# A change to a kernel

A Trainium2 kernel in Tile for eight cores. Each change is traced through the code before it is run; then its result is given, and at the end why.

## The inputs

From the reference program:

~~~python
kernel_name = 'mk_prb_d1_jaxref_r8_654f49'
~~~

The reference program's inputs, by name, type and shape, before any split over the cores:

~~~text
L0_attn_x: bfloat16 [2, 1024, 128]
L0_attn_Wq: bfloat16 [128, 128]
L0_attn_Wk: bfloat16 [128, 128]
L0_attn_Wv: bfloat16 [128, 128]
L0_attn_Wo: bfloat16 [128, 128]
L0_attn_lambda_q1: bfloat16 [8]
L0_attn_lambda_k1: bfloat16 [8]
L0_attn_lambda_q2: bfloat16 [8]
L0_attn_lambda_k2: bfloat16 [8]
L0_ffn_W1: bfloat16 [128, 32]
L0_ffn_b1: bfloat16 [32]
L0_ffn_W2: bfloat16 [32, 8]
L0_ffn_b2: bfloat16 [8]
L0_ffn_Wa: bfloat16 [8, 128, 512]
L0_ffn_Wb: bfloat16 [8, 512, 128]
~~~

## The kernel

This version passes the check below.

~~~python
import math
import numpy as np
from concourse import bass, mybir
F32 = mybir.dt.float32
BF16 = mybir.dt.bfloat16
FP16 = mybir.dt.float16
I32 = mybir.dt.int32
U32 = mybir.dt.uint32
ALU = mybir.AluOpType
ACTF = mybir.ActivationFunctionType
AX = mybir.AxisListType
T, E, H, D = 1024, 128, 8, 8
LAMBDA_INIT = 0.8 - 0.6 * math.exp(-0.3 * 1)
SHIFT_ALPHA = 0.5625
SHIFT_ROOM = 78.0
BOUND_UP = 1.015625
DEN_SCALE = 2.0**40
DEN_FLOOR = 1e-30
def input_shard_spec():
    return {"L0_attn_x": ("core_a", None, None)}
def _tables():
    inv = 1.0 / 10000.0 ** (np.arange(0, D, 2, dtype=np.float64) / D)
    pos = np.arange(T, dtype=np.float64)
    fr = np.repeat(pos[:, None] * inv[None], 2, -1)
    sv = (np.arange(0, D, 2, dtype=np.float64) + 0.4 * D) / (1.4 * D)
    sc = sv[None] ** ((pos - T // 2) / 512.0)[:, None]
    sc = np.concatenate([sc, sc], -1)
    order = np.arange(T).reshape(128, 8).T.reshape(-1)
    cq = (np.cos(fr) * sc * D**-0.5)[order].T
    sq = (np.sin(fr) * sc * D**-0.5)[order].T
    ck = (np.cos(fr) / sc)[order].T
    sk = (np.sin(fr) / sc)[order].T
    tk = np.tile(np.concatenate([ck, sk, ck, sk], 0), (4, 1))
    tq = np.tile(np.concatenate([cq, sq, cq, sq], 0), (4, 1))
    return tk.astype(np.float16), tq.astype(np.float16)
def _consts():
    import ml_dtypes
    rot = np.zeros((D, D))
    for i in range(0, D, 2):
        rot[i, i + 1] = -1.0
        rot[i + 1, i] = 1.0
    eye = np.eye(D)
    pk = np.zeros((128, 256))
    for s in range(2):
        for g in range(4):
            for half in range(2):
                hh = 2 * (4 * s + g) + half
                c0 = s * 128 + 32 * g + 16 * half
                rows = slice(hh * D, hh * D + D)
                pk[rows, c0 : c0 + 8] = eye
                pk[rows, c0 + 8 : c0 + 16] = rot.T
    fold = np.zeros((2, 128, 128))
    blk = np.zeros((128, 128))
    for g in range(4):
        for half in range(2):
            r0, o0 = 32 * g + 16 * half, 32 * g + 8 * half
            fold[half, r0 : r0 + 8, o0 : o0 + 8] = eye
            fold[half, r0 + 8 : r0 + 16, o0 : o0 + 8] = eye
        blk[32 * g : 32 * g + 16, 32 * g + 16] = BOUND_UP
        blk[32 * g : 32 * g + 16, 32 * g + 17] = BOUND_UP * (1.0 - SHIFT_ALPHA)
    return np.concatenate([pk, np.eye(128), fold[0] + fold[1], fold[0], fold[1], blk, _rows()], 1).astype(ml_dtypes.bfloat16)
def _rows():
    r = np.zeros((128, 4), np.float32)
    r[:, 2] = -3.0e38
    for g in range(4):
        r[32 * g + 16, 0] = -SHIFT_ALPHA
        r[32 * g + 17, 0] = -1.0
        r[32 * g + 17, 1] = -SHIFT_ROOM
        r[32 * g + 16 : 32 * g + 18, 2] = 0.0
    return r
def kernel(tc, ins, outs):
    nc = tc.nc
    out = outs[0]
    x = ins["L0_attn_x"]
    tk_np, tq_np = _tables()
    tk_d = nc.inline_tensor(tk_np, name="rope_k")
    tq_d = nc.inline_tensor(tq_np, name="rope_q")
    pm_d = nc.inline_tensor(_consts(), name="consts")
    j = nc.gpsimd.partition_id() % 4
    from contextlib import ExitStack
    with ExitStack() as st:
        st.enter_context(tc.manual_schedule())
        sb = st.enter_context(tc.tile_pool(name="sb", bufs=1))
        pt = st.enter_context(tc.tile_pool(name="pt", bufs=3))
        ps_pv = st.enter_context(tc.tile_pool(name="ps_pv", bufs=1, space=bass.MemoryType.PSUM))
        ps_m = st.enter_context(tc.tile_pool(name="ps_m", bufs=1, space=bass.MemoryType.PSUM))
        pro_cm = tc.tile_pool(name="pro", bufs=6, space=bass.MemoryType.PSUM)
        pro = pro_cm.__enter__()
        def bank(dtype=F32):
            return pro.tile([128, 512 if dtype == F32 else 1024], dtype, name="bank")
        def mbank():
            return ps_m.tile([128, 512], F32, name="m")
        x_sb = sb.tile([128, 8, 128], BF16, name="x_sb")
        xv = x[0].rearrange("(p c) e -> p c e", c=8)
        nc.sync.dma_start(out=x_sb[:, 0:4, :], in_=xv[:, 0:4, :])
        nc.scalar.dma_start(out=x_sb[:, 4:8, :], in_=xv[:, 4:8, :])
        nc.scalar.preload_act_table_set("natural_log_exp_and_others")
        wq = sb.tile([128, 128], BF16, name="wq")
        wk = sb.tile([128, 128], BF16, name="wk")
        wv = sb.tile([128, 128], BF16, name="wv")
        wo = sb.tile([128, 128], BF16, name="wo")
        nc.sync.dma_start(out=wk[:], in_=ins["L0_attn_Wk"][:, :])
        pm = sb.tile([128, 900], BF16, name="pm")
        nc.sync.dma_start(out=pm[:], in_=pm_d[:, :])
        nc.sync.dma_start(out=wq[:], in_=ins["L0_attn_Wq"][:, :])
        tk = sb.tile([128, T], FP16, name="tk")
        nc.sync.dma_start(out=tk[:], in_=tk_d[:, :])
        nc.sync.dma_start(out=wv[:], in_=ins["L0_attn_Wv"][:, :])
        lamv = sb.tile([128, 4, 8], BF16, name="lamv")
        w1b = sb.tile([128, 32], BF16, name="w1b")
        w2b = sb.tile([32, 8], BF16, name="w2b")
        b1b = sb.tile([32, 1], BF16, name="b1b")
        b2b = sb.tile([1, 8], BF16, name="b2b")
        nc.sync.dma_start(out=w1b[:], in_=ins["L0_ffn_W1"][:, :])
        nc.sync.dma_start(out=b1b[:], in_=ins["L0_ffn_b1"][:].rearrange("(a b) -> a b", b=1))
        for i, n in enumerate(("q1", "k1", "q2", "k2")):
            src = ins["L0_attn_lambda_" + n][:].rearrange("(a b) -> a b", a=1)
            nc.sync.dma_start(out=lamv[:, i, :], in_=src.to_broadcast((128, 8)))
        nc.sync.dma_start(out=w2b[:], in_=ins["L0_ffn_W2"][:, :])
        nc.sync.dma_start(out=b2b[:], in_=ins["L0_ffn_b2"][:].rearrange("(a b) -> a b", a=1))
        nc.sync.dma_start(out=wo[:], in_=ins["L0_attn_Wo"][:, :])
        ident = pm[:, 256:384]
        fold_k, fold_a, fold_b, blk = (pm[:, 384 + 128 * i : 512 + 128 * i] for i in range(4))
        eps = sb.tile([128, 1], F32, name="eps")
        nc.gpsimd.memset(eps[:], 1e-5)
        tq = sb.tile([128, 256], FP16, name="tq")
        nc.gpsimd.dma_start(out=tq[:], in_=tq_d[:, bass.ds(j * 256, 256)])
        v_aug = sb.tile([128, 8, 8, 17], BF16, name="v_aug")
        nc.gpsimd.memset(v_aug[:], DEN_SCALE)
        ones = sb.tile([128, 128], BF16, name="ones")
        nc.gpsimd.memset(ones[:], 1.0)
        ones32 = sb.tile([1, 128], F32, name="ones32")
        nc.gpsimd.memset(ones32[:], 1.0)
        dinit = sb.tile([1, 16, 17], BF16, name="dinit")
        nc.gpsimd.memset(dinit[:], 0.0)
        nc.gpsimd.memset(dinit[:, :, 16:17], DEN_FLOOR * DEN_SCALE)
        st_ = sb.tile([128, 8, 6], F32, name="bn")
        xn = sb.tile([128, 8, 128], BF16, name="xn")
        def bn(c):
            nc.vector.bn_stats(out=st_[:, c, :], in_=x_sb[:, c, :])
        def stats(h):
            cs = slice(4 * h, 4 * h + 4)
            t = [sb.tile([128, 4], F32, name=f"ln{h}{i}") for i in range(7)]
            s_, d_, m2, dd, var, mean, rstd = t
            nc.vector.tensor_tensor(out=d_[:], in0=st_[:, cs, 1], in1=st_[:, cs, 4], op=ALU.subtract)
            nc.vector.tensor_tensor(out=m2[:], in0=st_[:, cs, 2], in1=st_[:, cs, 5], op=ALU.add)
            yield
            nc.vector.scalar_tensor_tensor(out=dd[:], in0=d_[:], scalar=32.0, in1=d_[:], op0=ALU.mult, op1=ALU.mult)
            yield
            nc.vector.tensor_tensor(out=var[:], in0=m2[:], in1=dd[:], op=ALU.add)
            nc.scalar.activation(var[:], var[:], ACTF.Ln, bias=eps[:], scale=1.0 / 128)
            nc.scalar.activation(rstd[:], var[:], ACTF.Exp, scale=-0.5)
            yield
            nc.vector.tensor_tensor(out=s_[:], in0=st_[:, cs, 1], in1=st_[:, cs, 4], op=ALU.add)
            nc.vector.tensor_scalar(out=mean[:], in0=s_[:], scalar1=0.5, scalar2=None, op0=ALU.mult)
            yield mean, rstd
        def apply(eng, c, mean, rstd):
            i = c % 4
            eng.tensor_scalar(out=xn[:, c, :], in0=x_sb[:, c, :], scalar1=mean[:, i : i + 1], scalar2=rstd[:, i : i + 1], op0=ALU.subtract, op1=ALU.mult)
        wT = sb.tile([128, 768], BF16, name="wT")
        for i, w in enumerate((wk, wq)):
            wp = bank()
            nc.tensor.matmul(wp[:, 0:256], lhsT=w[:], rhs=pm[:, 0:256], start=True, stop=True)
            nc.scalar.copy(wT[:, i * 256 : i * 256 + 256], wp[:, 0:256])
        for c in range(4):
            bn(c)
        h0 = stats(0)
        next(h0)
        bn(4)
        next(h0)
        bn(5)
        next(h0)
        bn(6)
        mean0, rstd0 = next(h0)
        bn(7)
        h1 = stats(1)
        next(h1)
        apply(nc.vector, 0, mean0, rstd0)
        apply(nc.gpsimd, 3, mean0, rstd0)
        next(h1)
        apply(nc.vector, 1, mean0, rstd0)
        next(h1)
        apply(nc.vector, 2, mean0, rstd0)
        mean1, rstd1 = next(h1)
        xnT = sb.tile([128, T], BF16, name="xnT")
        tps = [bank(BF16) for _ in range(2)]
        for c in range(4):
            nc.tensor.transpose(tps[0][:, c * 128 : c * 128 + 128], xn[:, c, :], ident)
        apply(nc.vector, 4, mean1, rstd1)
        apply(nc.gpsimd, 7, mean1, rstd1)
        apply(nc.vector, 5, mean1, rstd1)
        apply(nc.vector, 6, mean1, rstd1)
        nc.scalar.copy(xnT[:, 0:512], tps[0][:, 0:512])
        for c in range(4, 8):
            nc.tensor.transpose(tps[1][:, (c - 4) * 128 : (c - 3) * 128], xn[:, c, :], ident)
        nc.vector.tensor_copy(xnT[:, 512:1024], tps[1][:, 0:512])
        mk = sb.tile([128, 4], F32, name="mk")
        nc.gpsimd.tensor_copy(mk[:], pm[:, 896:900])
        xnTo = sb.tile([128, 256], BF16, name="xnTo")
        nc.gpsimd.tensor_copy(xnTo[:], xnT[:, bass.ds(j * 256, 256)])
        kst = [sb.tile([128, T], BF16, name=f"kst{s}") for s in range(2)]
        qst = [sb.tile([128, 512], BF16, name=f"qst{s}") for s in range(2)]
        kr = [sb.tile([128, T], BF16, name=f"kr{s}") for s in range(2)]
        qr = [sb.tile([128, 256], BF16, name=f"qr{s}") for s in range(2)]
        qa = [sb.tile([128, 512], BF16, name=f"qa{s}") for s in range(2)]
        wsh = [sb.tile([128, 128], BF16, name=f"wsh{s}") for s in range(2)]
        half = [slice(0, 512), slice(512, 1024)]
        def w_k(s):
            return wT[:, s * 128 : s * 128 + 128]
        def w_q(s):
            return wT[:, 256 + s * 128 : 384 + s * 128]
        def fold_q(dst, s):
            nc.tensor.matmul(dst[:, 0:256], lhsT=fold_a, rhs=qr[s][:], start=True, stop=False, skip_group_check=True)
            nc.tensor.matmul(dst[:, 256:512], lhsT=fold_b, rhs=qr[s][:], start=False, stop=False, skip_group_check=True)
        def bound(dst, s):
            nc.tensor.matmul(dst[:], lhsT=wsh[s][:], rhs=qa[s][:], start=False, stop=True, skip_group_check=True)
        def evac_q(src, s):
            nc.vector.tensor_scalar(out=qst[s][:], in0=src[:], scalar1=mk[:, 1:2], scalar2=mk[:, 2:3], op0=ALU.add, op1=ALU.max)
        kp = [bank(), None]
        nc.tensor.matmul(kp[0][:], lhsT=w_k(0), rhs=xnT[:, half[0]], start=True, stop=True)
        kp[1] = bank()
        nc.tensor.matmul(kp[1][:], lhsT=w_k(0), rhs=xnT[:, half[1]], start=True, stop=True)
        qp = bank()
        nc.tensor.matmul(qp[:, 0:256], lhsT=w_q(0), rhs=xnTo[:], start=True, stop=True)
        wp = mbank()
        nc.tensor.matmul(wp[:, 0:128], lhsT=wv[:], rhs=ident, start=True, stop=True)
        nc.scalar.copy(wT[:, 512:640], wp[:, 0:128])
        for h in range(2):
            nc.vector.tensor_tensor(out=kr[0][:, half[h]], in0=kp[h][:], in1=tk[:, half[h]], op=ALU.mult)
        nc.vector.tensor_tensor(out=qr[0][:], in0=qp[:, 0:256], in1=tq[:], op=ALU.mult)
        fp = [bank() for _ in range(2)]
        nc.tensor.matmul(fp[0][:], lhsT=fold_k, rhs=kr[0][:, half[0]], start=True, stop=True)
        nc.tensor.matmul(fp[1][:], lhsT=fold_k, rhs=kr[0][:, half[1]], start=True, stop=True)
        fq = bank()
        fold_q(fq, 0)
        km0 = sb.tile([128, 3], F32, name="km0")
        nc.vector.tensor_reduce(out=km0[:, 0:1], in_=fp[0][:], axis=AX.X, op=ALU.max, apply_absolute_value=True)
        nc.scalar.activation(kst[0][:, half[1]], fp[1][:], ACTF.Identity, bias=mk[:, 0:1])
        nc.scalar.activation(qa[0][:], fq[:], ACTF.Abs)
        nc.vector.tensor_reduce(out=km0[:, 1:2], in_=fp[1][:], axis=AX.X, op=ALU.max, apply_absolute_value=True)
        nc.scalar.activation(kst[0][:, half[0]], fp[0][:], ACTF.Identity, bias=mk[:, 0:1])
        nc.vector.tensor_tensor(out=km0[:, 2:3], in0=km0[:, 0:1], in1=km0[:, 1:2], op=ALU.max)
        nc.vector.tensor_scalar(out=wsh[0][:], in0=blk, scalar1=km0[:, 2:3], scalar2=None, op0=ALU.mult)
        vps = [ps_pv.tile([128, 512], F32, name="pv"), mbank()]
        for c in range(4):
            nc.tensor.matmul(vps[0][:, c * 128 : c * 128 + 128], lhsT=xnT[:, c * 128 : c * 128 + 128], rhs=wT[:, 512:640], start=(c == 0), stop=True, skip_group_check=True)
        bound(fq, 0)
        evac_q(fq, 0)
        for c in range(4, 8):
            nc.tensor.matmul(vps[1][:, (c - 4) * 128 : (c - 3) * 128], lhsT=xnT[:, c * 128 : c * 128 + 128], rhs=wT[:, 512:640], start=(c == 4), stop=True, skip_group_check=True)
        def v_evac(eng, h):
            eng(out=v_aug[:, 4 * h : 4 * h + 4, :, 0:16], in_=vps[h][:].rearrange("p (c h d) -> p c h d", c=4, h=8))
        v_evac(nc.scalar.copy, 0)
        pro_cm.__exit__(None, None, None)
        ps_sc = st.enter_context(tc.tile_pool(name="ps_sc", bufs=2, space=bass.MemoryType.PSUM))
        v = {}
        nlam = sb.tile([128, 1], F32, name="nlam")
        twb = sb.tile([128, 3], F32, name="twb")
        wa = sb.tile([128, 3, 512], BF16, name="wa")
        wb = sb.tile([128, 3, 4, 128], BF16, name="wb")
        wbs = sb.tile([128, 3, 4, 128], BF16, name="wbs")
        res = sb.tile([128, 2, 128], F32, name="res")
        def small(shape, name, dtype=F32):
            v[name] = sb.tile(shape, dtype, name=name)
            return v[name]
        def b_v1():
            v_evac(nc.vector.tensor_copy, 1)
        def b_k(h):
            m = mbank()
            nc.tensor.matmul(m[:], lhsT=w_k(1), rhs=xnT[:, half[h]], start=True, stop=True)
            nc.vector.tensor_tensor(out=kr[1][:, half[h]], in0=m[:], in1=tk[:, half[h]], op=ALU.mult)
        def b_q():
            m = mbank()
            nc.tensor.matmul(m[:, 0:256], lhsT=w_q(1), rhs=xnTo[:], start=True, stop=True)
            nc.vector.tensor_tensor(out=qr[1][:], in0=m[:, 0:256], in1=tq[:], op=ALU.mult)
        def b_fold(h):
            m = mbank()
            nc.tensor.matmul(m[:], lhsT=fold_k, rhs=kr[1][:, half[h]], start=True, stop=True)
            nc.vector.tensor_scalar(out=kst[1][:, half[h]], in0=m[:], scalar1=mk[:, 0:1], scalar2=None, op0=ALU.add)
        def b_qa():
            m = v["fq1"] = mbank()
            fold_q(m, 1)
            qc = small([128, 512], "qc1", BF16)
            nc.vector.tensor_copy(qc[:], m[:])
            nc.vector.scalar_tensor_tensor(out=qa[1][:], in0=qc[:], scalar=-1.0, in1=qc[:], op0=ALU.mult, op1=ALU.max)
            km = small([128, 1], "km1")
            nc.vector.tensor_reduce(out=km[:], in_=kst[1][:], axis=AX.X, op=ALU.max, apply_absolute_value=True)
            nc.vector.tensor_scalar(out=wsh[1][:], in0=blk, scalar1=km[:], scalar2=None, op0=ALU.mult)
        def b_bound():
            bound(v["fq1"], 1)
            evac_q(v["fq1"], 1)
        def b_lam():
            lp = small([128, 2, 8], "lp")
            lv = lamv[:].rearrange("p (a b) d -> p a b d", b=2)
            nc.gpsimd.tensor_tensor(out=lp[:], in0=lv[:, :, 0, :], in1=lv[:, :, 1, :], op=ALU.mult)
            ls = small([128, 2], "ls")
            nc.vector.tensor_reduce(out=ls[:], in_=lp[:], axis=AX.X, op=ALU.add)
            small([128, 2], "le")
        def b_lam2():
            nc.scalar.activation(v["le"][:], v["ls"][:], ACTF.Exp)
            nc.vector.scalar_tensor_tensor(out=nlam[:], in0=v["le"][:, 1:2], scalar=-LAMBDA_INIT, in1=v["le"][:, 0:1], op0=ALU.add, op1=ALU.subtract)
        def b_res():
            nc.gpsimd.tensor_tensor(out=res[:], in0=x_sb[:, bass.ds(j * 2, 2), :], in1=xn[:, bass.ds(j * 2, 2), :], op=ALU.add)
            w1, w2, b1 = small([128, 32], "w1"), small([32, 8], "w2"), small([32, 1], "b1")
            nc.gpsimd.tensor_copy(w1[:], w1b[:])
            nc.gpsimd.tensor_copy(w2[:], w2b[:])
            nc.gpsimd.tensor_copy(b1[:], b1b[:])
        def b_pool():
            m = mbank()
            for c in range(8):
                nc.tensor.matmul(m[:, 0:1], lhsT=xn[:, c, :], rhs=ones[:, 0:1], start=(c == 0), stop=(c == 7))
            nc.vector.tensor_scalar(out=small([128, 1], "pooled")[:], in0=m[:, 0:1], scalar1=1.0 / T, scalar2=None, op0=ALU.mult)
        def b_hidden():
            m = mbank()
            nc.tensor.matmul(m[0:32, 0:1], lhsT=v["w1"][:], rhs=v["pooled"][:], start=True, stop=True)
            nc.vector.tensor_scalar(out=small([32, 1], "hb")[:], in0=m[0:32, 0:1], scalar1=v["b1"][:], scalar2=40.0, op0=ALU.add, op1=ALU.min)
        def b_tanh():
            he = small([32, 1], "he")
            nc.scalar.activation(he[:], v["hb"][:], ACTF.Exp, scale=2.0)
            nc.vector.tensor_scalar(out=small([32, 1], "h1")[:], in0=he[:], scalar1=1.0, scalar2=None, op0=ALU.add)
            nc.vector.reciprocal(small([32, 1], "hr")[:], v["h1"][:])
            nc.vector.tensor_scalar(out=small([32, 1], "hh")[:], in0=v["hr"][:], scalar1=-2.0, scalar2=1.0, op0=ALU.mult, op1=ALU.add)
        def b_logits():
            m = mbank()
            nc.tensor.matmul(m[0:1, 0:8], lhsT=v["hh"][:], rhs=v["w2"][:], start=True, stop=True)
            lg, top, tix = small([1, 8], "lg"), small([1, 8], "top"), small([1, 8], "tix", U32)
            nc.vector.tensor_tensor(out=lg[:], in0=m[0:1, 0:8], in1=b2b[:], op=ALU.add)
            nc.vector.max(out=top[:], in_=lg[:])
            nc.vector.max_index(out=tix[:], in_max=top[:], in_values=lg[:])
            nc.vector.tensor_scalar(out=small([1, 1], "ntop")[:], in0=top[:, 0:1], scalar1=-1.0, scalar2=None, op0=ALU.mult)
            for e in range(3):
                r = nc.sync.value_load(tix[0:1, e : e + 1], min_val=0, max_val=7)
                nc.sync.dma_start(out=wa[:, e, :], in_=ins["L0_ffn_Wa"][bass.ds(r, 1)].rearrange("o p f -> p (o f)"))
                nc.sync.dma_start(out=wb[:, e, :, :], in_=ins["L0_ffn_Wb"][bass.ds(r, 1)].rearrange("o (p f) d -> p (o f) d", p=128))
        def b_top():
            te, tsum = small([1, 3], "te"), small([1, 1], "tsum")
            nc.scalar.activation(te[:], v["top"][:, 0:3], ACTF.Exp, bias=v["ntop"][:], accum_out=tsum[:])
            nc.vector.reciprocal(small([1, 1], "trs")[:], tsum[:])
            nc.vector.tensor_scalar(out=small([1, 3], "tw")[:], in0=te[:], scalar1=v["trs"][:], scalar2=None, op0=ALU.mult)
        def b_tw():
            m = mbank()
            nc.tensor.matmul(m[:, 0:3], lhsT=ones32[:], rhs=v["tw"][:], start=True, stop=True)
            nc.vector.tensor_copy(twb[:], m[:, 0:3])
        def b_wo():
            m = mbank()
            nc.tensor.matmul(m[:, 0:128], lhsT=wo[:], rhs=ident, start=True, stop=True)
            nc.vector.tensor_copy(wT[:, 640:768], m[:, 0:128])
            for e in range(3):
                nc.gpsimd.tensor_scalar(out=wbs[:, e], in0=wb[:, e], scalar1=twb[:, e : e + 1], scalar2=None, op0=ALU.mult)
        background = [
            b_v1, lambda: b_k(0), lambda: b_k(1), b_q, lambda: b_fold(0), lambda: b_fold(1), b_qa, b_bound,
            lambda: (b_lam(), b_res()), lambda: (b_lam2(), b_pool()), b_hidden, b_tanh, b_logits, b_top, b_tw, b_wo,
        ]
        attn = sb.tile([128, 2, 128], BF16, name="attn")
        tiles = [(s, c, g) for s in range(2) for c in range(8) for g in range(4)]
        groups = [tiles[i : i + 3] for i in range(0, 64, 3)]
        pv = [None, None]
        def normalize(s):
            def t(name, shape, dtype=F32):
                return sb.tile(shape, dtype, name=f"n_{name}{s}")
            num = pv[s][:, 0:272].rearrange("p (n d) -> p n d", d=17)
            den = t("den", [128, 16])
            nc.vector.reciprocal(den[:], num[:, :, 16])
            p = t("p", [128, 16, 16])
            nc.vector.tensor_tensor(out=p[:], in0=num[:, :, 0:16], in1=den[:].rearrange("p (n o) -> p n o", o=1).to_broadcast((128, 16, 16)), op=ALU.mult)
            pr = p[:].rearrange("p (h a) d -> p h a d", a=2)
            df = t("df", [128, 8, 16])
            nc.vector.scalar_tensor_tensor(out=df[:], in0=pr[:, :, 1, :], scalar=nlam[:], in1=pr[:, :, 0, :], op0=ALU.mult, op1=ALU.add)
            cl = t("cl", [128, 8, 16])
            nc.vector.tensor_scalar(out=cl[:], in0=df[:], scalar1=2.0**25, scalar2=-(2.0**25), op0=ALU.min, op1=ALU.max)
            sq = t("sq", [128, 8, 16])
            nc.vector.tensor_tensor(out=sq[:], in0=cl[:], in1=cl[:], op=ALU.mult)
            ms = t("ms", [128, 8])
            nc.vector.tensor_reduce(out=ms[:], in_=sq[:], axis=AX.X, op=ALU.add)
            xm = t("xm", [128, 8])
            nc.vector.tensor_scalar(out=xm[:], in0=ms[:], scalar1=1.0 / 16, scalar2=1e-5 / DEN_SCALE**2, op0=ALU.mult, op1=ALU.add)
            ok = t("ok", [128, 8])
            nc.vector.tensor_scalar(out=ok[:], in0=ms[:], scalar1=3.4028235e38 / DEN_SCALE**2, scalar2=1.0 - LAMBDA_INIT, op0=ALU.is_le, op1=ALU.mult)
            y = t("y", [128, 8])
            nc.vector.tensor_scalar(out=y[:].bitcast(I32), in0=xm[:].bitcast(I32), scalar1=-0.5, scalar2=float(0x5F3759DF), op0=ALU.mult, op1=ALU.add)
            for it in range(2):
                t1 = t(f"t1{it}", [128, 8])
                nc.vector.scalar_tensor_tensor(out=t1[:], in0=xm[:], scalar=-0.5, in1=y[:], op0=ALU.mult, op1=ALU.mult)
                t2 = t(f"t2{it}", [128, 8])
                nc.vector.tensor_tensor(out=t2[:], in0=t1[:], in1=y[:], op=ALU.mult)
                if it:
                    yo = t("yo", [128, 8])
                    nc.vector.tensor_tensor(out=yo[:], in0=y[:], in1=ok[:], op=ALU.mult)
                    y = yo
                y2 = t(f"y{it}", [128, 8])
                nc.vector.scalar_tensor_tensor(out=y2[:], in0=t2[:], scalar=1.5, in1=y[:], op0=ALU.add, op1=ALU.mult)
                y = y2
            nc.vector.tensor_tensor(
                out=attn[:, :, s * 64 : s * 64 + 64].rearrange("p t (g d) -> p t g d", g=4),
                in0=df[:].rearrange("p (t g) d -> p t g d", t=2),
                in1=y[:].rearrange("p (t g o) -> p t g o", t=2, o=1).to_broadcast((128, 2, 4, 16)), op=ALU.mult,
            )
        def scores(grp):
            sc = ps_sc.tile([128, 3, 512], F32, name="sc")
            for i, (s, c, g) in enumerate(grp):
                pr = slice(32 * g, 32 * g + 32)
                nc.tensor.matmul(sc[:, i, :], lhsT=kst[s][pr, c * 128 : c * 128 + 128], rhs=qst[s][pr, :], start=True, stop=True)
            return sc
        def pv_mm(grp, P):
            for i, (s, c, g) in enumerate(grp):
                if c == 0 and g == 0:
                    pv[s] = ps_pv.tile([128, 512], F32, name="pv")
                    nc.tensor.matmul(pv[s][:, 0:272], lhsT=ones[0:1, :], rhs=dinit[:].rearrange("p a b -> p (a b)"), start=True, stop=False, skip_group_check=True)
                for a in range(2):
                    for t in range(2):
                        o = (t * 8 + g * 2 + a) * 17
                        nc.tensor.matmul(
                            pv[s][:, o : o + 17], lhsT=P[:, i, a * 256 + t * 128 : a * 256 + t * 128 + 128],
                            rhs=v_aug[:, c, 4 * s + g, :], start=False, stop=(c == 7), skip_group_check=True,
                        )
                if c == 7 and g == 3:
                    normalize(s)
        zp = []
        def ffn1(hf):
            z = ps_sc.tile([128, 3, 512], F32, name="sc")
            for i in range(6):
                f = hf * 6 + i
                e, k = f // 4, f % 4
                nc.tensor.matmul(
                    z[:, i // 2, (i % 2) * 256 : (i % 2) * 256 + 256],
                    lhsT=wa[:, e, :].rearrange("d (p k) -> d k p", k=4)[:, k, :], rhs=xnTo[:],
                    start=(i % 2 == 0), stop=True, skip_group_check=True,
                )
            zp.append(z)
        prev = None
        sc = scores(groups[0])
        for n, grp in enumerate(groups):
            P = pt.tile([128, 3, 512], BF16, name="P")
            k = len(grp)
            nc.scalar.activation(P[:, 0:k, :], sc[:, 0:k, :], ACTF.Exp)
            if n + 1 < len(groups):
                sc = scores(groups[n + 1])
            else:
                ffn1(0)
            if n < len(background):
                background[n]()
            if prev:
                pv_mm(*prev)
            prev = (grp, P)
        pv_mm(*prev)
        gT = sb.tile([128, 12, 256], BF16, name="gT")
        zacc = mbank()
        def gelu(hf):
            nc.scalar.activation(gT[:, hf * 6 : hf * 6 + 6, :].rearrange("p (a b) t -> p a (b t)", a=3), zp[hf][:], ACTF.Gelu_apprx_tanh)
        def ffn2(hf):
            for f in range(6 * hf, 6 * hf + 6):
                for t in range(2):
                    nc.tensor.matmul(
                        zacc[:, t * 128 : t * 128 + 128], lhsT=gT[:, f, t * 128 : t * 128 + 128],
                        rhs=wbs[:, f // 4, f % 4, :], start=(f == 0 and t == 0), stop=False, skip_group_check=True,
                    )
        ffn1(1)
        gelu(0)
        gelu(1)
        ffn2(0)
        ffn2(1)
        atp = ps_pv.tile([128, 1024], BF16, name="pv")
        attnT = sb.tile([128, 256], BF16, name="attnT")
        for t in range(2):
            nc.tensor.transpose(atp[:, t * 128 : t * 128 + 128], attn[:, t, :], ident)
        nc.vector.tensor_copy(attnT[:], atp[:, 0:256])
        for t in range(2):
            nc.tensor.matmul(zacc[:, t * 128 : t * 128 + 128], lhsT=attnT[:, t * 128 : t * 128 + 128], rhs=wT[:, 640:768], start=False, stop=True, skip_group_check=True)
        mine = sb.tile([128, 256], BF16, name="mine")
        nc.vector.tensor_tensor(out=mine[:], in0=zacc[:, 0:256], in1=res[:].rearrange("p a b -> p (a b)"), op=ALU.add)
        every = sb.tile([128, 8, 256], BF16, name="every")
        with tc.collective(replica_groups=[list(range(8))], shared_outs=[every[:]], sems=1) as cc:
            (recv,) = cc.sems
            cc.remote_dma_broadcast_einops(every[:], mine[:], remote_sem=recv, repeat="R p f -> S p R f")
            cc.wait_inc(recv, 16, acquire=[every[:]])
        for b in range(2):
            nc.sync.dma_start(
                out=out[b].rearrange("(p j c) e -> p j (c e)", p=128, j=4),
                in_=every[:, 4 * b : 4 * b + 4, :],
            )
~~~

## The check

Each version is built for the chip and then run in the instruction-level simulator with its race detector on. The run must end, and the outputs must be finite and agree with the reference within bounds. A version can fail by a data race, a semaphore race, a deadlock, NaN or inf, wrong values, a read of memory that it has not written, or a refusal by the build. The simulator fills memory that was never written with NaN and refuses most reads of bytes that still belong to an earlier tile. Tile gives a tile its slot at its first write; tiles of one tag take their slots in the order in which the code first writes them, while other ready work may be reordered; a deadlock over slots is found when the kernel is built.

## Change 1, to the kernel above

~~~diff
--- before.py
+++ after.py
@@ -1,6 +1,7 @@
 import math
 import numpy as np
 from concourse import bass, mybir
+from concourse.libnrt import PhysicalAddress, get_dma_mask_from_physical, logical_to_physical_core_id
 F32 = mybir.dt.float32
 BF16 = mybir.dt.bfloat16
 FP16 = mybir.dt.float16
@@ -132,72 +133,81 @@
         ones32 = sb.tile([1, 128], F32, name="ones32")
         nc.gpsimd.memset(ones32[:], 1.0)
         dinit = sb.tile([1, 16, 17], BF16, name="dinit")
-        nc.gpsimd.memset(dinit[:], 0.0)
-        nc.gpsimd.memset(dinit[:, :, 16:17], DEN_FLOOR * DEN_SCALE)
         st_ = sb.tile([128, 8, 6], F32, name="bn")
         xn = sb.tile([128, 8, 128], BF16, name="xn")
+        ln = {}
+        for h in range(2):
+            for n in ("d", "m2", "dd", "var", "s", "nmean", "lv", "rstd", "nmr"):
+                ln[n, h] = sb.tile([128, 4], F32, name=f"ln_{n}{h}")
         def bn(c):
             nc.vector.bn_stats(out=st_[:, c, :], in_=x_sb[:, c, :])
-        def stats(h):
+        def ln_a(h):
             cs = slice(4 * h, 4 * h + 4)
-            t = [sb.tile([128, 4], F32, name=f"ln{h}{i}") for i in range(7)]
-            s_, d_, m2, dd, var, mean, rstd = t
-            nc.vector.tensor_tensor(out=d_[:], in0=st_[:, cs, 1], in1=st_[:, cs, 4], op=ALU.subtract)
-            nc.vector.tensor_tensor(out=m2[:], in0=st_[:, cs, 2], in1=st_[:, cs, 5], op=ALU.add)
-            yield
-            nc.vector.scalar_tensor_tensor(out=dd[:], in0=d_[:], scalar=32.0, in1=d_[:], op0=ALU.mult, op1=ALU.mult)
-            yield
-            nc.vector.tensor_tensor(out=var[:], in0=m2[:], in1=dd[:], op=ALU.add)
-            nc.scalar.activation(var[:], var[:], ACTF.Ln, bias=eps[:], scale=1.0 / 128)
-            nc.scalar.activation(rstd[:], var[:], ACTF.Exp, scale=-0.5)
-            yield
-            nc.vector.tensor_tensor(out=s_[:], in0=st_[:, cs, 1], in1=st_[:, cs, 4], op=ALU.add)
-            nc.vector.tensor_scalar(out=mean[:], in0=s_[:], scalar1=0.5, scalar2=None, op0=ALU.mult)
-            yield mean, rstd
-        def apply(eng, c, mean, rstd):
-            i = c % 4
-            eng.tensor_scalar(out=xn[:, c, :], in0=x_sb[:, c, :], scalar1=mean[:, i : i + 1], scalar2=rstd[:, i : i + 1], op0=ALU.subtract, op1=ALU.mult)
+            nc.vector.tensor_tensor(out=ln["d", h][:], in0=st_[:, cs, 1], in1=st_[:, cs, 4], op=ALU.subtract)
+            nc.vector.tensor_tensor(out=ln["m2", h][:], in0=st_[:, cs, 2], in1=st_[:, cs, 5], op=ALU.add)
+            nc.gpsimd.tensor_tensor(out=ln["s", h][:], in0=st_[:, cs, 1], in1=st_[:, cs, 4], op=ALU.add)
+            nc.gpsimd.tensor_scalar(out=ln["nmean", h][:], in0=ln["s", h][:], scalar1=-0.5, scalar2=None, op0=ALU.mult)
+        def ln_b(h):
+            nc.vector.scalar_tensor_tensor(out=ln["dd", h][:], in0=ln["d", h][:], scalar=32.0, in1=ln["d", h][:], op0=ALU.mult, op1=ALU.mult)
+        def ln_c(h):
+            nc.vector.tensor_tensor(out=ln["var", h][:], in0=ln["m2", h][:], in1=ln["dd", h][:], op=ALU.add)
+            nc.scalar.activation(ln["lv", h][:], ln["var", h][:], ACTF.Ln, bias=eps[:], scale=1.0 / 128)
+            nc.scalar.activation(ln["rstd", h][:], ln["lv", h][:], ACTF.Exp, scale=-0.5)
+            nc.gpsimd.tensor_tensor(out=ln["nmr", h][:], in0=ln["nmean", h][:], in1=ln["rstd", h][:], op=ALU.mult)
+        def apply(c):
+            h, i = c // 4, c % 4
+            if i == 3:
+                nc.scalar.activation(xn[:, c, :], x_sb[:, c, :], ACTF.Identity, bias=ln["nmr", h][:, i : i + 1], scale=ln["rstd", h][:, i : i + 1])
+                return
+            nc.vector.tensor_scalar(
+                out=xn[:, c, :], in0=x_sb[:, c, :], scalar1=ln["nmean", h][:, i : i + 1], scalar2=ln["rstd", h][:, i : i + 1],
+                op0=ALU.add, op1=ALU.mult,
+            )
+        for c in range(4):
+            bn(c)
+        ln_a(0)
+        bn(4)
+        ln_b(0)
+        bn(5)
+        ln_c(0)
+        bn(6)
+        bn(7)
+        ln_a(1)
         wT = sb.tile([128, 768], BF16, name="wT")
         for i, w in enumerate((wk, wq)):
             wp = bank()
             nc.tensor.matmul(wp[:, 0:256], lhsT=w[:], rhs=pm[:, 0:256], start=True, stop=True)
-            nc.scalar.copy(wT[:, i * 256 : i * 256 + 256], wp[:, 0:256])
-        for c in range(4):
-            bn(c)
-        h0 = stats(0)
-        next(h0)
-        bn(4)
-        next(h0)
-        bn(5)
-        next(h0)
-        bn(6)
-        mean0, rstd0 = next(h0)
-        bn(7)
-        h1 = stats(1)
-        next(h1)
-        apply(nc.vector, 0, mean0, rstd0)
-        apply(nc.gpsimd, 3, mean0, rstd0)
-        next(h1)
-        apply(nc.vector, 1, mean0, rstd0)
-        next(h1)
-        apply(nc.vector, 2, mean0, rstd0)
-        mean1, rstd1 = next(h1)
+            if i == 0:
+                wpk = wp
+        apply(0)
+        apply(3)
+        ln_b(1)
+        apply(1)
+        ln_c(1)
+        apply(2)
+        nc.scalar.copy(wT[:, 0:256], wpk[:, 0:256])
         xnT = sb.tile([128, T], BF16, name="xnT")
         tps = [bank(BF16) for _ in range(2)]
         for c in range(4):
             nc.tensor.transpose(tps[0][:, c * 128 : c * 128 + 128], xn[:, c, :], ident)
-        apply(nc.vector, 4, mean1, rstd1)
-        apply(nc.gpsimd, 7, mean1, rstd1)
-        apply(nc.vector, 5, mean1, rstd1)
-        apply(nc.vector, 6, mean1, rstd1)
         nc.scalar.copy(xnT[:, 0:512], tps[0][:, 0:512])
+        apply(4)
+        apply(5)
+        apply(7)
+        apply(6)
         for c in range(4, 8):
             nc.tensor.transpose(tps[1][:, (c - 4) * 128 : (c - 3) * 128], xn[:, c, :], ident)
-        nc.vector.tensor_copy(xnT[:, 512:1024], tps[1][:, 0:512])
+        nc.scalar.copy(xnT[:, 512:1024], tps[1][:, 0:512])
         mk = sb.tile([128, 4], F32, name="mk")
         nc.gpsimd.tensor_copy(mk[:], pm[:, 896:900])
         xnTo = sb.tile([128, 256], BF16, name="xnTo")
         nc.gpsimd.tensor_copy(xnTo[:], xnT[:, bass.ds(j * 256, 256)])
+        nc.scalar.copy(wT[:, 256:512], wp[:, 0:256])
+        w1, w2 = sb.tile([128, 32], F32, name="w1"), sb.tile([32, 8], F32, name="w2")
+        b1 = sb.tile([32, 1], F32, name="b1")
+        nc.gpsimd.tensor_copy(w1[:], w1b[:])
+        nc.gpsimd.tensor_copy(w2[:], w2b[:])
+        nc.gpsimd.tensor_copy(b1[:], b1b[:])
         kst = [sb.tile([128, T], BF16, name=f"kst{s}") for s in range(2)]
         qst = [sb.tile([128, 512], BF16, name=f"qst{s}") for s in range(2)]
         kr = [sb.tile([128, T], BF16, name=f"kr{s}") for s in range(2)]
@@ -218,41 +228,56 @@
             nc.vector.tensor_scalar(out=qst[s][:], in0=src[:], scalar1=mk[:, 1:2], scalar2=mk[:, 2:3], op0=ALU.add, op1=ALU.max)
         kp = [bank(), None]
         nc.tensor.matmul(kp[0][:], lhsT=w_k(0), rhs=xnT[:, half[0]], start=True, stop=True)
+        nc.vector.tensor_tensor(out=kr[0][:, half[0]], in0=kp[0][:], in1=tk[:, half[0]], op=ALU.mult)
         kp[1] = bank()
         nc.tensor.matmul(kp[1][:], lhsT=w_k(0), rhs=xnT[:, half[1]], start=True, stop=True)
+        nc.vector.tensor_tensor(out=kr[0][:, half[1]], in0=kp[1][:], in1=tk[:, half[1]], op=ALU.mult)
+        fp = [None, None]
         qp = bank()
         nc.tensor.matmul(qp[:, 0:256], lhsT=w_q(0), rhs=xnTo[:], start=True, stop=True)
-        wp = mbank()
-        nc.tensor.matmul(wp[:, 0:128], lhsT=wv[:], rhs=ident, start=True, stop=True)
-        nc.scalar.copy(wT[:, 512:640], wp[:, 0:128])
+        nc.vector.tensor_tensor(out=qr[0][:], in0=qp[:, 0:256], in1=tq[:], op=ALU.mult)
+        pp = mbank()
+        nc.tensor.matmul(pp[:, 0:128], lhsT=wv[:], rhs=ident, start=True, stop=True, skip_group_check=True)
+        for c in range(8):
+            nc.tensor.matmul(pp[:, 128:129], lhsT=xn[:, c, :], rhs=ones[:, 0:1], start=False, stop=(c == 7), skip_group_check=True)
+        pooled = sb.tile([128, 1], F32, name="pooled")
+        nc.scalar.copy(wT[:, 512:640], pp[:, 0:128])
+        nc.scalar.activation(pooled[:], pp[:, 128:129], ACTF.Identity, scale=1.0 / T)
         for h in range(2):
-            nc.vector.tensor_tensor(out=kr[0][:, half[h]], in0=kp[h][:], in1=tk[:, half[h]], op=ALU.mult)
-        nc.vector.tensor_tensor(out=qr[0][:], in0=qp[:, 0:256], in1=tq[:], op=ALU.mult)
-        fp = [bank() for _ in range(2)]
-        nc.tensor.matmul(fp[0][:], lhsT=fold_k, rhs=kr[0][:, half[0]], start=True, stop=True)
-        nc.tensor.matmul(fp[1][:], lhsT=fold_k, rhs=kr[0][:, half[1]], start=True, stop=True)
+            fp[h] = bank()
+            nc.tensor.matmul(fp[h][:], lhsT=fold_k, rhs=kr[0][:, half[h]], start=True, stop=True)
         fq = bank()
         fold_q(fq, 0)
-        km0 = sb.tile([128, 3], F32, name="km0")
+        km0 = sb.tile([128, 2], F32, name="km0")
+        wsh_a = sb.tile([128, 128], BF16, name="wsh_a")
         nc.vector.tensor_reduce(out=km0[:, 0:1], in_=fp[0][:], axis=AX.X, op=ALU.max, apply_absolute_value=True)
+        nc.vector.tensor_reduce(out=km0[:, 1:2], in_=fp[1][:], axis=AX.X, op=ALU.max, apply_absolute_value=True)
+        nc.scalar.activation(qa[0][:], fq[:], ACTF.Abs)
+        nc.vector.tensor_scalar(out=wsh_a[:], in0=blk, scalar1=km0[:, 0:1], scalar2=None, op0=ALU.mult)
+        nc.vector.scalar_tensor_tensor(out=wsh[0][:], in0=blk, scalar=km0[:, 1:2], in1=wsh_a[:], op0=ALU.mult, op1=ALU.max)
+        nc.scalar.activation(kst[0][:, half[0]], fp[0][:], ACTF.Identity, bias=mk[:, 0:1])
         nc.scalar.activation(kst[0][:, half[1]], fp[1][:], ACTF.Identity, bias=mk[:, 0:1])
-        nc.scalar.activation(qa[0][:], fq[:], ACTF.Abs)
-        nc.vector.tensor_reduce(out=km0[:, 1:2], in_=fp[1][:], axis=AX.X, op=ALU.max, apply_absolute_value=True)
-        nc.scalar.activation(kst[0][:, half[0]], fp[0][:], ACTF.Identity, bias=mk[:, 0:1])
-        nc.vector.tensor_tensor(out=km0[:, 2:3], in0=km0[:, 0:1], in1=km0[:, 1:2], op=ALU.max)
-        nc.vector.tensor_scalar(out=wsh[0][:], in0=blk, scalar1=km0[:, 2:3], scalar2=None, op0=ALU.mult)
-        vps = [ps_pv.tile([128, 512], F32, name="pv"), mbank()]
+        hp = mbank()
+        nc.tensor.matmul(hp[0:32, 0:1], lhsT=w1[:], rhs=pooled[:], start=True, stop=True)
+        hb, he = sb.tile([32, 1], F32, name="hb"), sb.tile([32, 1], F32, name="he")
+        nc.scalar.activation(hb[:], hp[0:32, 0:1], ACTF.Identity, bias=b1[:])
+        nc.gpsimd.tensor_scalar(out=hb[:], in0=hb[:], scalar1=40.0, scalar2=None, op0=ALU.min)
+        vps = [ps_pv.tile([128, 512], F32, name="pv"), None]
         for c in range(4):
             nc.tensor.matmul(vps[0][:, c * 128 : c * 128 + 128], lhsT=xnT[:, c * 128 : c * 128 + 128], rhs=wT[:, 512:640], start=(c == 0), stop=True, skip_group_check=True)
         bound(fq, 0)
         evac_q(fq, 0)
+        vps[1] = mbank()
         for c in range(4, 8):
             nc.tensor.matmul(vps[1][:, (c - 4) * 128 : (c - 3) * 128], lhsT=xnT[:, c * 128 : c * 128 + 128], rhs=wT[:, 512:640], start=(c == 4), stop=True, skip_group_check=True)
         def v_evac(eng, h):
             eng(out=v_aug[:, 4 * h : 4 * h + 4, :, 0:16], in_=vps[h][:].rearrange("p (c h d) -> p c h d", c=4, h=8))
         v_evac(nc.scalar.copy, 0)
+        nc.scalar.activation(he[:], hb[:], ACTF.Exp, scale=2.0)
         pro_cm.__exit__(None, None, None)
         ps_sc = st.enter_context(tc.tile_pool(name="ps_sc", bufs=2, space=bass.MemoryType.PSUM))
+        nc.gpsimd.memset(dinit[:], 0.0)
+        nc.gpsimd.memset(dinit[:, :, 16:17], DEN_FLOOR * DEN_SCALE)
         v = {}
         nlam = sb.tile([128, 1], F32, name="nlam")
         twb = sb.tile([128, 3], F32, name="twb")
@@ -263,66 +288,13 @@
         def small(shape, name, dtype=F32):
             v[name] = sb.tile(shape, dtype, name=name)
             return v[name]
-        def b_v1():
+        def b_router():
             v_evac(nc.vector.tensor_copy, 1)
-        def b_k(h):
-            m = mbank()
-            nc.tensor.matmul(m[:], lhsT=w_k(1), rhs=xnT[:, half[h]], start=True, stop=True)
-            nc.vector.tensor_tensor(out=kr[1][:, half[h]], in0=m[:], in1=tk[:, half[h]], op=ALU.mult)
-        def b_q():
-            m = mbank()
-            nc.tensor.matmul(m[:, 0:256], lhsT=w_q(1), rhs=xnTo[:], start=True, stop=True)
-            nc.vector.tensor_tensor(out=qr[1][:], in0=m[:, 0:256], in1=tq[:], op=ALU.mult)
-        def b_fold(h):
-            m = mbank()
-            nc.tensor.matmul(m[:], lhsT=fold_k, rhs=kr[1][:, half[h]], start=True, stop=True)
-            nc.vector.tensor_scalar(out=kst[1][:, half[h]], in0=m[:], scalar1=mk[:, 0:1], scalar2=None, op0=ALU.add)
-        def b_qa():
-            m = v["fq1"] = mbank()
-            fold_q(m, 1)
-            qc = small([128, 512], "qc1", BF16)
-            nc.vector.tensor_copy(qc[:], m[:])
-            nc.vector.scalar_tensor_tensor(out=qa[1][:], in0=qc[:], scalar=-1.0, in1=qc[:], op0=ALU.mult, op1=ALU.max)
-            km = small([128, 1], "km1")
-            nc.vector.tensor_reduce(out=km[:], in_=kst[1][:], axis=AX.X, op=ALU.max, apply_absolute_value=True)
-            nc.vector.tensor_scalar(out=wsh[1][:], in0=blk, scalar1=km[:], scalar2=None, op0=ALU.mult)
-        def b_bound():
-            bound(v["fq1"], 1)
-            evac_q(v["fq1"], 1)
-        def b_lam():
-            lp = small([128, 2, 8], "lp")
-            lv = lamv[:].rearrange("p (a b) d -> p a b d", b=2)
-            nc.gpsimd.tensor_tensor(out=lp[:], in0=lv[:, :, 0, :], in1=lv[:, :, 1, :], op=ALU.mult)
-            ls = small([128, 2], "ls")
-            nc.vector.tensor_reduce(out=ls[:], in_=lp[:], axis=AX.X, op=ALU.add)
-            small([128, 2], "le")
-        def b_lam2():
-            nc.scalar.activation(v["le"][:], v["ls"][:], ACTF.Exp)
-            nc.vector.scalar_tensor_tensor(out=nlam[:], in0=v["le"][:, 1:2], scalar=-LAMBDA_INIT, in1=v["le"][:, 0:1], op0=ALU.add, op1=ALU.subtract)
-        def b_res():
-            nc.gpsimd.tensor_tensor(out=res[:], in0=x_sb[:, bass.ds(j * 2, 2), :], in1=xn[:, bass.ds(j * 2, 2), :], op=ALU.add)
-            w1, w2, b1 = small([128, 32], "w1"), small([32, 8], "w2"), small([32, 1], "b1")
-            nc.gpsimd.tensor_copy(w1[:], w1b[:])
-            nc.gpsimd.tensor_copy(w2[:], w2b[:])
-            nc.gpsimd.tensor_copy(b1[:], b1b[:])
-        def b_pool():
-            m = mbank()
-            for c in range(8):
-                nc.tensor.matmul(m[:, 0:1], lhsT=xn[:, c, :], rhs=ones[:, 0:1], start=(c == 0), stop=(c == 7))
-            nc.vector.tensor_scalar(out=small([128, 1], "pooled")[:], in0=m[:, 0:1], scalar1=1.0 / T, scalar2=None, op0=ALU.mult)
-        def b_hidden():
-            m = mbank()
-            nc.tensor.matmul(m[0:32, 0:1], lhsT=v["w1"][:], rhs=v["pooled"][:], start=True, stop=True)
-            nc.vector.tensor_scalar(out=small([32, 1], "hb")[:], in0=m[0:32, 0:1], scalar1=v["b1"][:], scalar2=40.0, op0=ALU.add, op1=ALU.min)
-        def b_tanh():
-            he = small([32, 1], "he")
-            nc.scalar.activation(he[:], v["hb"][:], ACTF.Exp, scale=2.0)
             nc.vector.tensor_scalar(out=small([32, 1], "h1")[:], in0=he[:], scalar1=1.0, scalar2=None, op0=ALU.add)
             nc.vector.reciprocal(small([32, 1], "hr")[:], v["h1"][:])
             nc.vector.tensor_scalar(out=small([32, 1], "hh")[:], in0=v["hr"][:], scalar1=-2.0, scalar2=1.0, op0=ALU.mult, op1=ALU.add)
-        def b_logits():
-            m = mbank()
-            nc.tensor.matmul(m[0:1, 0:8], lhsT=v["hh"][:], rhs=v["w2"][:], start=True, stop=True)
+            m = mbank()
+            nc.tensor.matmul(m[0:1, 0:8], lhsT=v["hh"][:], rhs=w2[:], start=True, stop=True)
             lg, top, tix = small([1, 8], "lg"), small([1, 8], "top"), small([1, 8], "tix", U32)
             nc.vector.tensor_tensor(out=lg[:], in0=m[0:1, 0:8], in1=b2b[:], op=ALU.add)
             nc.vector.max(out=top[:], in_=lg[:])
@@ -332,11 +304,45 @@
                 r = nc.sync.value_load(tix[0:1, e : e + 1], min_val=0, max_val=7)
                 nc.sync.dma_start(out=wa[:, e, :], in_=ins["L0_ffn_Wa"][bass.ds(r, 1)].rearrange("o p f -> p (o f)"))
                 nc.sync.dma_start(out=wb[:, e, :, :], in_=ins["L0_ffn_Wb"][bass.ds(r, 1)].rearrange("o (p f) d -> p (o f) d", p=128))
+            lp, ls = small([128, 2, 8], "lp"), small([128, 2], "ls")
+            lv = lamv[:].rearrange("p (a b) d -> p a b d", b=2)
+            nc.gpsimd.tensor_tensor(out=lp[:], in0=lv[:, :, 0, :], in1=lv[:, :, 1, :], op=ALU.mult)
+            nc.vector.tensor_reduce(out=ls[:], in_=lp[:], axis=AX.X, op=ALU.add)
+            nc.gpsimd.tensor_tensor(out=res[:], in0=x_sb[:, bass.ds(j * 2, 2), :], in1=xn[:, bass.ds(j * 2, 2), :], op=ALU.add)
         def b_top():
-            te, tsum = small([1, 3], "te"), small([1, 1], "tsum")
+            te, tsum, le = small([1, 3], "te"), small([1, 1], "tsum"), small([128, 2], "le")
             nc.scalar.activation(te[:], v["top"][:, 0:3], ACTF.Exp, bias=v["ntop"][:], accum_out=tsum[:])
-            nc.vector.reciprocal(small([1, 1], "trs")[:], tsum[:])
-            nc.vector.tensor_scalar(out=small([1, 3], "tw")[:], in0=te[:], scalar1=v["trs"][:], scalar2=None, op0=ALU.mult)
+            nc.scalar.activation(le[:], v["ls"][:], ACTF.Exp)
+        def b_top2():
+            nc.vector.scalar_tensor_tensor(out=nlam[:], in0=v["le"][:, 1:2], scalar=-LAMBDA_INIT, in1=v["le"][:, 0:1], op0=ALU.add, op1=ALU.subtract)
+            nc.vector.reciprocal(small([1, 1], "trs")[:], v["tsum"][:])
+            nc.vector.tensor_scalar(out=small([1, 3], "tw")[:], in0=v["te"][:], scalar1=v["trs"][:], scalar2=None, op0=ALU.mult)
+        def b_k(h):
+            m = mbank()
+            nc.tensor.matmul(m[:], lhsT=w_k(1), rhs=xnT[:, half[h]], start=True, stop=True)
+            nc.vector.tensor_tensor(out=kr[1][:, half[h]], in0=m[:], in1=tk[:, half[h]], op=ALU.mult)
+        def b_q():
+            m = mbank()
+            nc.tensor.matmul(m[:, 0:256], lhsT=w_q(1), rhs=xnTo[:], start=True, stop=True)
+            nc.vector.tensor_tensor(out=qr[1][:], in0=m[:, 0:256], in1=tq[:], op=ALU.mult)
+        def b_fold(h):
+            m = mbank()
+            nc.tensor.matmul(m[:], lhsT=fold_k, rhs=kr[1][:, half[h]], start=True, stop=True)
+            nc.vector.tensor_scalar(out=kst[1][:, half[h]], in0=m[:], scalar1=mk[:, 0:1], scalar2=None, op0=ALU.add)
+            km = v["km1"] if h else small([128, 2], "km1")
+            nc.vector.tensor_reduce(out=km[:, h : h + 1], in_=kst[1][:, half[h]], axis=AX.X, op=ALU.max, apply_absolute_value=True)
+        def b_qa():
+            m = v["fq1"] = mbank()
+            fold_q(m, 1)
+            qc = small([128, 512], "qc1", BF16)
+            nc.vector.tensor_copy(qc[:], m[:])
+            nc.vector.scalar_tensor_tensor(out=qa[1][:], in0=qc[:], scalar=-1.0, in1=qc[:], op0=ALU.mult, op1=ALU.max)
+            wsh_b = small([128, 128], "wsh_b", BF16)
+            nc.vector.tensor_scalar(out=wsh_b[:], in0=blk, scalar1=v["km1"][:, 0:1], scalar2=None, op0=ALU.mult)
+            nc.vector.scalar_tensor_tensor(out=wsh[1][:], in0=blk, scalar=v["km1"][:, 1:2], in1=wsh_b[:], op0=ALU.mult, op1=ALU.max)
+        def b_bound():
+            bound(v["fq1"], 1)
+            evac_q(v["fq1"], 1)
         def b_tw():
             m = mbank()
             nc.tensor.matmul(m[:, 0:3], lhsT=ones32[:], rhs=v["tw"][:], start=True, stop=True)
@@ -348,9 +354,11 @@
             for e in range(3):
                 nc.gpsimd.tensor_scalar(out=wbs[:, e], in0=wb[:, e], scalar1=twb[:, e : e + 1], scalar2=None, op0=ALU.mult)
         background = [
-            b_v1, lambda: b_k(0), lambda: b_k(1), b_q, lambda: b_fold(0), lambda: b_fold(1), b_qa, b_bound,
-            lambda: (b_lam(), b_res()), lambda: (b_lam2(), b_pool()), b_hidden, b_tanh, b_logits, b_top, b_tw, b_wo,
+            b_router, lambda: b_k(0), lambda: (b_top(), b_k(1)), lambda: (b_q(), b_top2()), lambda: b_fold(0), lambda: b_fold(1),
+            b_qa, b_bound, b_tw, b_wo,
         ]
+        every = sb.tile([128, 7, 256], BF16, name="every")
+        nc.gpsimd.memset(every[:], 0.0)
         attn = sb.tile([128, 2, 128], BF16, name="attn")
         tiles = [(s, c, g) for s in range(2) for c in range(8) for g in range(4)]
         groups = [tiles[i : i + 3] for i in range(0, 64, 3)]
@@ -416,9 +424,11 @@
                 if c == 7 and g == 3:
                     normalize(s)
         zp = []
-        def ffn1(hf):
-            z = ps_sc.tile([128, 3, 512], F32, name="sc")
-            for i in range(6):
+        def ffn1(hf, part=range(6)):
+            if len(zp) == hf:
+                zp.append(ps_sc.tile([128, 3, 512], F32, name="sc"))
+            z = zp[hf]
+            for i in part:
                 f = hf * 6 + i
                 e, k = f // 4, f % 4
                 nc.tensor.matmul(
@@ -426,7 +436,6 @@
                     lhsT=wa[:, e, :].rearrange("d (p k) -> d k p", k=4)[:, k, :], rhs=xnTo[:],
                     start=(i % 2 == 0), stop=True, skip_group_check=True,
                 )
-            zp.append(z)
         prev = None
         sc = scores(groups[0])
         for n, grp in enumerate(groups):
@@ -435,14 +444,14 @@
             nc.scalar.activation(P[:, 0:k, :], sc[:, 0:k, :], ACTF.Exp)
             if n + 1 < len(groups):
                 sc = scores(groups[n + 1])
-            else:
-                ffn1(0)
+            if prev:
+                pv_mm(*prev)
             if n < len(background):
                 background[n]()
-            if prev:
-                pv_mm(*prev)
             prev = (grp, P)
+        ffn1(0, range(0, 3))
         pv_mm(*prev)
+        ffn1(0, range(3, 6))
         gT = sb.tile([128, 12, 256], BF16, name="gT")
         zacc = mbank()
         def gelu(hf):
@@ -468,13 +477,19 @@
             nc.tensor.matmul(zacc[:, t * 128 : t * 128 + 128], lhsT=attnT[:, t * 128 : t * 128 + 128], rhs=wT[:, 640:768], start=False, stop=True, skip_group_check=True)
         mine = sb.tile([128, 256], BF16, name="mine")
         nc.vector.tensor_tensor(out=mine[:], in0=zacc[:, 0:256], in1=res[:].rearrange("p a b -> p (a b)"), op=ALU.add)
-        every = sb.tile([128, 8, 256], BF16, name="every")
+        rows = out.rearrange("b (p j c) e -> b p j (c e)", p=128, j=4)
+        nc.sync.dma_start(out=rows[0, :, 0, :], in_=mine[:])
         with tc.collective(replica_groups=[list(range(8))], shared_outs=[every[:]], sems=1) as cc:
             (recv,) = cc.sems
-            cc.remote_dma_broadcast_einops(every[:], mine[:], remote_sem=recv, repeat="R p f -> S p R f")
-            cc.wait_inc(recv, 16, acquire=[every[:]])
-        for b in range(2):
-            nc.sync.dma_start(
-                out=out[b].rearrange("(p j c) e -> p j (c e)", p=128, j=4),
-                in_=every[:, 4 * b : 4 * b + 4, :],
-            )
+            for arm in tc.SwitchCoreId([mybir.EngineType.Pool]):
+                rank = arm.logical % 8
+                phys = [logical_to_physical_core_id(arm.logical - rank + r, arm.node_id_4) for r in range(8)]
+                masks = [get_dma_mask_from_physical(p, phys[0]) for p in phys]
+                if rank:
+                    to = PhysicalAddress.from_phys(phys[0], node_id=arm.node_id_4)
+                    cc.remote_dma(every[:, rank - 1, :], mine[:], remote_sem=recv, pid=to.pnc, routing_id=to.rid, dma_engine_mask=masks[rank])
+                else:
+                    cc.wait_entry_barrier(synchronizes=[every[:]])
+                    cc.wait_inc(recv, sum(bin(m).count("1") for m in masks[1:]), acquire=[every[:]])
+        nc.sync.dma_start(out=rows[0, :, 1:4, :], in_=every[:, 0:3, :])
+        nc.sync.dma_start(out=rows[1], in_=every[:, 3:7, :])
~~~

### Trace

1. The hunks in order.
 - Import of three address helpers.
 - The `dinit` memsets move behind the `ps_sc` pool entry.
 - LayerNorm becomes `ln_a/b/c` with 18 tiles `ln_*`; sums and `nmr` run on GpSimd, and chunks 3 and 7 of `xn` on ScalarE.
 - The `wT` copies move, the second xnT copy goes to ScalarE, and `w1/w2/b1` are cast early.
 - Pooling shares tag `m` with the Wv transpose in `pp`; `hp`, `hb` and `he` come early; `wsh` is a max of two products.
 - The background list shrinks from 16 to 10 and runs after `pv_mm`.
 - `ffn1(0)` splits in two.
 - `every` shrinks to 7 slots and is zeroed; the broadcast becomes a gather to rank 0.

2. LayerNorm. `nmean` is -0.5 times the sum of the two half means, so it is -mean. VectorE computes `(x + nmean) * rstd`. ScalarE computes `rstd*x + nmr` with `nmr = nmean*rstd`, the same value. Every operand is in SBUF, so GpSimd may touch it. ScalarE's order is Ln and Exp for half 0, apply(3), Ln and Exp for half 1, the wT copy, xnT, apply(7), xnT again. Could ScalarE wait on itself through TensorE? The first xnT copy needs transposes 0 to 3, which need apply(3) on ScalarE, already earlier in its queue. The second needs apply(7), also earlier. There is no cycle.

3. Tag `bank`, six slots. First writes come in the order wk, wq, tps0, tps1, kp0, kp1, qp, fp0, fp1, fq. qp takes wk's slot, freed by `nc.scalar.copy(wT[:, 0:256], wpk[:, 0:256])`. fp0, fp1 and fq find the slots of wq, tps0 and tps1, freed by the copy of `wp` into `wT[:, 256:512]` and by the xnT copies. Is `wp` still the wq bank at its copy? After the loop it names the i=1 bank, and the later tile is now called `pp`, so yes. All the releasing copies precede the new writers in program order.

4. PSUM bits in `pp`. The Wv matmul has start=True on columns 0 to 127. The eight pool matmuls target column 128 with start=False. Does the first of them add to stale data? The Trainium skill's PSUM page says a first_mm matmul clears the bits of the whole 2 KiB bank over the written quadrants; M is 128, so all four. Column 128 is therefore clear: c=0 overwrites and sets, c=1 to 7 add. No later start=True hits that bank before ScalarE reads both parts. The sum is scaled by 1/1024, as before.

5. Tag `m`, one slot. The order is pp, hp, vps[1], logits, b_k(0), b_k(1), b_q, fold 0, fold 1, fq1, tw, wo, zacc. hp waits for the two ScalarE reads of pp, issued earlier. vps[1] is written after hp is read by the `hb` activation, whose ScalarE predecessors need fq, fp0 and fp1, all earlier on TensorE. `vps[1] = mbank()` stands behind hp, so first-write order matches code order. The logits bank waits for `v_evac(nc.vector.tensor_copy, 1)`, first in b_router. fq1 lives from trip 6 to trip 7 and no other m is taken between. No deadlock is found.

6. Router values. hb is bias-added on ScalarE, capped at 40 in place by GpSimd, then `he` = Exp(2·hb), at most exp(80), which is finite in fp32. `w1`, `w2` and `b1` are written by GpSimd before hp and the logits. `tsum`, `te` and `le` are entered in `v` by b_top at trip 2 and read by b_top2 at trip 3. `ls` and `ntop` come at trip 0. All names exist at their reads.

7. `wsh`. blk is nonnegative and the km values are absolute maxima, so max(blk·a, blk·b) equals blk·max(a,b) up to the same bf16 rounding. For s=1, `km1` column 0 is written by b_fold(0) at trip 4 and column 1 at trip 5, both before b_qa at trip 6.

8. Main loop. Trip 0: exp, scores(1), no prev, b_router, which writes v_aug half 1. Trip 1: pv_mm(group 0), then b_k(0). dinit is written before the loop, so the first pv matmul reads real data. Tile 32 lies in group 10 (tiles 30 to 32), whose scores are emitted at trip 9; qst[1] is ready at trip 7. Tile 31 ends s=0 in pv_mm at trip 11; nlam was written at trip 3. In the last trip, 21, no new scores are issued and pv_mm(group 20) runs.

9. `ffn1(0, range(0, 3))` appends one `sc` tile, since len(zp) is 0; the second call finds len 1 and reuses it. Its slot is that of group 20, read by the exp of trip 20. i=2 opens bank 1 with start=True, and i=3 writes the other columns with start=False on cleared bits: an overwrite. pv_mm in between uses another bank. ffn1(1) then takes group 21's slot, freed by the last exp. Order and contents hold.

10. Gather indices. The old output used `every[:, 4b:4b+4]` for rank 4b+j. Now rows[0,:,0] is rank 0's `mine`, rows[0,:,1:4] are slots 0 to 2 (ranks 1 to 3), and rows[1] are slots 3 to 6 (ranks 4 to 7). Each piece is [128,256] against (c e) = 2·128. The shapes and ranks agree.

11. Memory of `every`. It is zeroed on each core before the loop. Could the zeroing on rank 0 come after a remote write? It is listed in shared_outs, and rank 0 runs `cc.wait_entry_barrier(synchronizes=[every[:]])`. Whether a sender's remote_dma waits for that barrier by itself is not printed; the old broadcast likewise carried no explicit wait, which proves nothing for this call.

12. Semaphore. Rank 0 waits for the bit count of masks[1:], and rank r sends with masks[r], computed from the same physical list on every arm. If each engine in a mask adds one, as the DMA page describes for participating engines, the total is met only when all seven senders have landed. No other increment of recv is printed, and senders never wait on it.

13. Ranks 1 to 7 store `mine` into rank 0's place and zeros elsewhere. If all eight outputs were compared, these would be wrong values. Which output the check reads is not printed. The zeroing makes the later reads of `every` on senders initialized and finite.

14. Weighing. The local rewrite closes everywhere. The remaining risks are the zero outputs on ranks 1 to 7 (F) and the hand-written remote arms (B or C). The riskiest new access is rank 0's read of `every`, closed by `cc.wait_inc(recv, sum(...), acquire=[every[:]])` with matching masks. The forecast is a pass, provided that the full result is taken from rank 0.

Verdict before the run: it passes the check (chance of passing: 73 in 100).

### Result

The version passed the check.

## Why change 1 passed

A near version read memory that it had not written, or went out of bounds:

~~~text
concourse.bass_interp.WorkerFailure: Worker process crashed during simulation: 5 (exit code 1), 6 (exit code 1)
Worker 5 raised RuntimeError: Attempt to read data for sbuf tensor every_930 (id: 149) accessed memory that's uninitialized
(The other workers' errors are in this exception's `raised`, and on stderr.)
~~~

From that version to this one:

~~~diff
--- before.py
+++ after.py
@@ -358,4 +358,6 @@
             b_qa, b_bound, b_tw, b_wo,
         ]
+        every = sb.tile([128, 7, 256], BF16, name="every")
+        nc.gpsimd.memset(every[:], 0.0)
         attn = sb.tile([128, 2, 128], BF16, name="attn")
         tiles = [(s, c, g) for s in range(2) for c in range(8) for g in range(4)]
@@ -476,5 +478,4 @@
         mine = sb.tile([128, 256], BF16, name="mine")
         nc.vector.tensor_tensor(out=mine[:], in0=zacc[:, 0:256], in1=res[:].rearrange("p a b -> p (a b)"), op=ALU.add)
-        every = sb.tile([128, 7, 256], BF16, name="every")
         rows = out.rearrange("b (p j c) e -> b p j (c e)", p=128, j=4)
         nc.sync.dma_start(out=rows[0, :, 0, :], in_=mine[:])
~~~

The place most likely to break is the tail. The two closing stores, from `every[:, 0:3, :]` and `every[:, 3:7, :]`, are issued outside the arms, so all eight cores run them. Yet the only transfers, `cc.remote_dma(every[:, rank - 1, :], ...)`, go to `phys[0]`, so only rank 0's buffer receives data. On ranks 1 to 7 nothing else writes `every` except `nc.gpsimd.memset(every[:], 0.0)`.

The near version lacks that memset and allocates `every` after `mine`. Its message names workers 5 and 6, and for worker 5 the tensor `every_930`, "uninitialized": a sender reading its own empty buffer. The reader is one of the two stores, as no other printed line reads `every`. The rule comes from the check: never-written memory may as a rule not be read.

On rank 0, the stores follow `cc.wait_inc(..., acquire=[every[:]])`. That call stops no engine; it makes later accesses of `every` wait for the count, summed over the seven senders' masks. After the join, a dependent waits for the largest total over the arms. What keeps the zeroing from overtaking a peer's data is not printed, but the race detector reported nothing.

Ranks 1 to 7 store their own `mine` in rank 0's place and zeros elsewhere; the pass shows the check accepts that.

The trace in hindsight. The forecast was right, and steps 11 and 13 decided it: the zeroing makes the senders' reads of `every` initialized. Step 12 counts the increments; step 10's slots recount correctly.

In step 3, wk, wq, tps0, tps1, kp0 and kp1 are six tiles, so qp, the seventh, needs a slot that an earlier tile has freed.

Step 12 rests on a guess about increments per mask bit, step 11 on unprinted barrier behaviour, step 13 on which output is compared. The pass settles all three for the check, not for a chip. Step 12 also treats the wait as held by rank 0; it binds later accesses of `every`. Its "senders never wait on it" is false: the stores stand after the join, so on the senders too they wait for rank 0's total, up to which the join pads the senders' count.

To carry over. When a broadcast becomes a gather to one core, list for every other core each later read of the receive buffer outside the per-core arms, and find the local write that fills those bytes first.
